# A change to a kernel

A Trainium2 kernel in raw Bass. Each change is traced through the code before it is run; then its result is given, and at the end why.

## The inputs

From the reference program:

~~~python
kernel_name = 'mk_gnn_resnorm_d4_gnn_r32_ef7bf1'
~~~

The reference program's inputs, by name, type and shape:

~~~text
x: float32 [3125, 64]
src: int32 [103125]
dst: int32 [103125]
edge_attr_32: float32 [103125, 32]
edge_type_16: int32 [103125]
edge_weight1: float32 [103125, 1]
L1_gnn_q1_w: float32 [64, 64]
L1_gnn_q1_b: float32 [64]
L1_gnn_k1_w: float32 [64, 64]
L1_gnn_k1_b: float32 [64]
L1_gnn_v1_w: float32 [64, 64]
L1_gnn_v1_b: float32 [64]
L1_gnn_e1_w: float32 [32, 64]
L1_gnn_s1_w: float32 [64, 64]
L1_gnn_s1_b: float32 [64]
L1_gnn_q2_w: float32 [64, 64]
L1_gnn_q2_b: float32 [64]
L1_gnn_k2_w: float32 [64, 64]
L1_gnn_k2_b: float32 [64]
L1_gnn_v2_w: float32 [64, 64]
L1_gnn_v2_b: float32 [64]
L1_gnn_e2_w: float32 [32, 64]
L1_gnn_s2_w: float32 [64, 64]
L1_gnn_s2_b: float32 [64]
L1_gnn_skip_w: float32 [128, 64]
L1_gnn_skip_b: float32 [64]
L2_gnn_weight: float32 [16, 64, 64]
L3_gnn_W1: float32 [3, 128, 64]
L3_gnn_b1: float32 [3, 64]
L3_gnn_W2: float32 [3, 64, 64]
L3_gnn_b2: float32 [3, 64]
~~~

## The kernel

This version passes the check below. Parts that the changes do not touch are left out, as marked.

~~~python
from contextlib import ExitStack
import numpy as np
import concourse.bass as bass
from concourse import mybir
N, D, E, DE, R = 3125, 64, 103125, 32, 16
P = 128
TC = 4
EC = TC * P
C = -(-E // EC)
C += C % 2
CH = C // 2
T = C * TC
# ... lines 13 to 17 left out
TB = -(-T // P)
UA = 2 * 4
GC = UA // 2
GT = GC * TC
NG = -(-C // GC)
NS = 2
LW = GC + 1
B = 4
PF = 2 * P + 1
GB = 4
GROUPS = [(b, min(GB, NB - b)) for b in range(0, NB, GB)]
G = len(GROUPS)
KA = D + DE + 1
U = 4
V = 2
BIG = 1e38
EPS = 1e-5
def gnn_kernel(nc, src, typ, wgt, dst_row, dst_prev, dst_tile, first, edge_t, x, W, out):
    f32, i32, bf16, f8 = mybir.dt.float32, mybir.dt.int32, mybir.dt.bfloat16, mybir.dt.float8e4
    u8 = mybir.dt.uint8
    ALU, ACT, AX = mybir.AluOpType, mybir.ActivationFunctionType, mybir.AxisListType
    SUM, ATT, REL, MAX = "sum", "att", "rel", "max"
    ROUNDS = [SUM, ATT, ATT, REL, MAX, MAX, MAX]
    NR = len(ROUNDS)
    def dram(name, shape, dt):
        return nc.dram_tensor(name, shape, dt).ap()
    srcs = [dram(f"src_table{r}", (NP * R if k == REL else NP, D), f32) for r, k in enumerate(ROUNDS)]
    width = [{ATT: KA, MAX: D}.get(k, 0) for k in ROUNDS]
    dsts = [dram(f"dst_table{r}", (NT, 3 * w), bf16) if w else None for r, w in enumerate(width)]
    onehots = dram("onehots", (C, P, EC), u8)
# ... lines 48 to 53 stand in the diff
        def sb(name, shape, dt=f32):
            return ctx.enter_context(nc.sbuf_tensor(name, shape, dt))
        def sem(name):
            return ctx.enter_context(nc.semaphore(name))
        ps = ctx.enter_context(nc.psum_tensor("ps", [P, 8, EC], f32))
# ... lines 59 to 80 left out
        src_i = sb("src_i", [P, T], i32)
# ... lines 82 to 115 left out
        idx = sb("idx", [P, U, 2 * TC], i32)
# ... lines 117 to 120 left out
        xe_a = edges_a[:, 0:UA * TC * KA].rearrange("p (u f) -> p u f", u=UA)
        idx_a = idx[:, :, :].rearrange("p u (h t) -> p (u h) t", h=2)
        sel = sb("sel", [P, U, 3 * EC], f8)
        win_sb = sb("win_sb", [P, U * 2 * TC * 3 * D // 2])
        win = win_sb[:, :].bitcast(bf16).rearrange("p (u f) -> p u f", u=U)
# ... lines 126 to 131 stand in the diff
        pen = sb("pen", [P, V, EC])
# ... lines 133 to 139 stand in the diff
        pens_sb = sb("pens_sb", [GT, NS, PF])
        tile_max = sb("tile_max", [GT, P])
# ... lines 142 to 148 stand in the diff
        run_in = sb("run_in", [1, GT])
# ... lines 150 to 162 stand in the diff
        chain_ps = ps[:, 4, :]
        score_t, first_ps, last_ps = chain_ps[0:GT, 0:P], chain_ps[0:1, P:P + GT], chain_ps[0:1, P + GT:P + 2 * GT]
        run_t = chain_ps[0:GT, P + 2 * GT:P + 2 * GT + 1]
        kept_ps = ps[0:KA, 5, 0:GT]
        weight_ps = ps[:, 5, GT:2 * GT]
# ... lines 168 to 174 left out
        zeros_stored = sem("zeros_stored")
        first_loaded = sem("first_loaded")
# ... lines 177 to 182 stand in the diff
        ids_turned = sem("ids_turned")
        ones_set = sem("ones_set")
# ... lines 185 to 231 left out
        kept = {}
        def shared(name, per_round):
            s_, before = kept.get(name) or (sem(name), 0)
            kept[name] = (s_, before + per_round)
            return Signal(s_, before)
        class Round:
            def __init__(self, r, kind):
# ... lines 239 to 245 stand in the diff
                self.hb_ready = shared("hb_ready", C_)
                if kind in (SUM, REL):
                    self.batch_ready = [shared(f"batch_ready_{h}", 16 * (1 + (kind == SUM)) * len(range(h * U, C, 2 * U)))
# ... lines 249 to 254 left out
                if kind == MAX:
                    self.pen_ready = shared("pen_ready", C_)
                    self.relu_ready = shared("relu_ready", C_)
                    self.lifted = shared("lifted", C_)
                if kind == ATT:
                    self.query_ready = shared("query_ready", C)
# ... lines 261 to 267 stand in the diff
                    self.seg_ready = shared("seg_ready", NG)
                    self.ends_turned = shared("ends_turned", NG)
                    self.run_carried = shared("run_carried", (NG - 1) // NS)
# ... lines 271 to 274 left out
                    self.kept_out = shared("kept_out", NG)
                    self.ref_ready = shared("ref_ready", NG)
# ... lines 277 to 287 stand in the diff
                    each = 2 if kind == MAX else 1
                    self.rows_ready = [shared(f"rows_ready_{s_}", 64 * each * len(range(s_, C_, U))) for s_ in range(U)]
                if kind == MAX:
# ... lines 291 to 297 stand in the diff
        rounds = [Round(r, k) for r, k in enumerate(ROUNDS)]
        def wait(eng, *pairs):
            found = []
            for s, value in pairs:
                if isinstance(value, int) and value <= 0:
                    continue
                if isinstance(s, Signal):
                    s, value = s.sem, value + s.before
                found.append((s, value if isinstance(value, int) else eng.to_reg(value)))
            if not all(isinstance(value, int) for _, value in found):
                eng.wait_ge(pool_pre, PRE_POOL)
            for s, value in found:
                eng.wait_ge(s, value)
        def sources_stored(q):
            if q.kind == REL:
                return [(q.src_stored[s], 16 * ((NB - s + V - 1) // V)) for s in range(V)]
            return [(q.src_stored[0], 16 * (G if q.r else 1))]
        def tables_stored(q):
            return sources_stored(q) + [(x, 16 * ((G - s + V - 1) // V)) for s, x in enumerate(q.dst_stored)]
        def chunks(eng, C, *stages, ring=U):
            lags = [lag for lag, _ in stages]
            head = max(lags) + ring
            def step(t, s, n):
                for lag, body in stages:
                    if not isinstance(t, int) or 0 <= t - lag < C:
                        body(t - lag, (s - lag) % ring, n + (s - lag) // ring)
            for t in range(head):
                step(t, t % ring, t // ring)
            loops = (C - head) // ring
            with eng.Fori(0, loops) as i:
                for k in range(head, head + ring):
                    step(ring * i + k, k % ring, i + k // ring)
            for t in range(head + loops * ring, C + max(lags)):
                step(t, t % ring, t // ring)
        def batch(c, s):
# ... lines 333 to 335 left out
            return s // U, m, slice(c, c + m) if isinstance(c, int) else bass.ds(c, m)
        def group(c, s, n):
# ... lines 338 to 345 stand in the diff
            return q.dve, PLACE[q.r]["dve"][g, name]
        def act_did(q, g, name):
# ... lines 348 to 352 left out
        def one(c):
            return slice(c, c + 1) if isinstance(c, int) else bass.ds(c, 1)
# ... lines 355 to 721 left out
        def _(sp):
# ... lines 723 to 770 left out
            sp.wait_ge(flags_made, 2)
            tile_flags = flags.rearrange("c (j e) -> (c j) e", e=P)
            sp.dma_start(tile_flags[0:whole * P, :].rearrange("(b p) e -> p b e", p=P),
# ... lines 774 to 779 stand in the diff
            sp.dma_start(pens[0:whole * P, :].rearrange("(b p) f -> p b f", p=P), tile_pens[:, 0:whole, :])\
                .then_inc(pens_stored, 16)
            sp.dma_start(pens[whole * P:T, :], tile_pens[0:T - whole * P, whole, :]).then_inc(pens_stored, 16)
            for q in rounds:
                r, k = q.r, q.kind
                kw = KA if k == ATT else D
                table = states[1] if k == ATT else states[0]
                def fetch_batch(c, s, n):
                    if not batch(c, s):
                        return
                    h, m, of = batch(c, s)
# ... lines 791 to 796 left out
                    wait(sp, (q.st_ready, c - U))
# ... lines 798 to 800 left out
                def fetch_edges(c, s, n):
                    wait(sp, (edge_turned, c - U + 1))
                    sp.dma_start(edge_in[:, s % U, :], edge_t[:, cols(c, EC)]).then_inc(edge_loaded[s % U], 16)
                def store_edges(c, s, n):
                    wait(sp, (edge_copied, c + 1))
                    sp.dma_start(edge_rows[cols(c, EC), :].rearrange("(j p) f -> p j f", p=P),
                                 edge_out[:, s % U, :].rearrange("p (j f) -> p j f", f=DE)).then_inc(edge_stored[s % U], 16)
                def fetch_near(c, s, n):
# ... lines 809 to 838 stand in the diff
                                 onehots.rearrange("(h c) p e -> c p h e", h=2)[one(c)]
                                 .rearrange("a p h e -> (a p) h e")).then_inc(q.in_ready[s].sem, 16)
                    for h in range(2):
                        sp.dma_start(sel[h * D:h * D + D, s, 2 * EC:].bitcast(u8),
                                     flags[one(c + h * CH)].to_broadcast([D, EC])).then_inc(q.in_ready[s].sem, 16)
                    fetch_windows(sp, q, c, s, 0)
                def store_onehots(c, s, n):
                    if not batch(c, s):
                        return
                    h, m, of = batch(c, s)
# ... lines 849 to 853 left out
                else:
                    if r == 1:
                        for h in range(2):
# ... lines 857 to 862 stand in the diff
                if k == SUM:
                    chunks(sp, q.steps, (0, fetch_batch), (0, fetch_edges), (3, store_edges), (U + 2, store_onehots),
                           ring=2 * U)
# ... lines 866 to 874 left out
        def _(pool):
# ... lines 876 to 899 left out
            for q in rounds:
                def gather(c, s, n):
                    wait(pool, *sources_stored(q), (q.idx_ready, c + 1), (q.turned, c - U + 1))
                    for j in range(q.per_step * TC):
                        pool.indirect_dma_start(rows[:, s, j * D:(j + 1) * D], None, srcs[q.r],
# ... lines 905 to 911 stand in the diff
                            .then_inc(q.rows_ready[s].sem, 16)
                if q.kind == ATT:
# ... lines 914 to 916 left out
                kw = KA if q.kind == ATT else D
                each, most, least = 16 * q.per_step, -(-q.steps // U), q.steps // U
                pool.wait_ge(ends_made, ENDS_MADE)
                for g, (b0, nb) in enumerate(GROUPS):
                    if g < G - 1 and q.r > 1:
# ... lines 922 to 930 stand in the diff
                            .then_inc(agg_ready[g], 16)
        @block.scalar
        def _(act):
            act.wait_ge(pool_pre, PRE_POOL)
            for l in range(2):
                act.wait_ge(pe_pre, 2 * l + 2)
                nc.scalar.activation(wqT[l][:, :], bank(0, l)[0:D, 0:D + 1], ACT.Copy).then_inc(act_pre, 1)
                nc.scalar.activation(wkebT[l][:, :], bank(0, l)[0:D, P:P + KA], ACT.Copy).then_inc(act_pre, 1)
            act.wait_ge(pe_pre, 6)
            for l in range(2):
                nc.scalar.activation(wquery[l][:, :], bank(1, l)[0:D + 1, 0:KA], ACT.Copy).then_inc(act_pre, 1)
            act.wait_ge(dve_pre, PRE_DEG)
            nc.scalar.activation(deg[:, :], deg[:, :], ACT.Sqrt).then_inc(act_pre, 1)
            for q in rounds:
                k = q.kind
                kw = KA if k == ATT else D
                def indices(c, s, n):
# ... lines 948 to 950 left out
                    wait(act, (q.rows_ready[s], 64 * q.per_step * n))
                    src_idx = rel_i if k == REL else src_i
                    if k == MAX:
                        nc.scalar.activation(idx[:, s, :].rearrange("p (j h) -> p h j", h=2),
                                             src_i[:, :].rearrange("p (h t) -> p h t", h=2)[:, :, cols(c, TC)],
                                             ACT.Copy).then_inc(q.idx_ready.sem, 1)
                        return
                    nc.scalar.activation(idx[:, s, 0:TC], src_idx[:, cols(c, TC)], ACT.Copy).then_inc(q.idx_ready.sem, 1)
                def penalty(c, s, n):
                    wait(act, (q.in_ready[s], 16 * (2 * TC + 3) * (n + 1)), (q.st_ready, c - V + 1))
                    nc.scalar.activation(pen[:, s % V, :], sel[:, s, 2 * EC:], ACT.Copy, scale=BIG, bias=-BIG)\
# ... lines 962 to 982 stand in the diff
                def kept(c, s, n):
                    if not group(c, s, n):
                        return
                    g, gs_, m = group(c, s, n)
# ... lines 987 to 994 stand in the diff
                    g, gs_, m = group(c, s, n)
# ... lines 996 to 1019 stand in the diff
                                         bias=b1[:, q.r - 4:q.r - 3]).then_inc(q.relu_ready.sem, 1)
# ... lines 1021 to 1026 stand in the diff
                                 hb[:, v, 0:TC * kw].rearrange("p (j f) -> p j f", f=kw))\
                        .then_inc(q.st_stored[v].sem, 16)
                def fetch_second(c, s, n):
                    wait(act, (q.turned, c - U + 1))
                    fetch_windows(act, q, c, s, 1)
                def store_pair(c, s, n):
                    wait(act, (q.hb_ready, c + 1))
                    of = hb[:, s, :].rearrange("p (j h f) -> p j h f", h=2, f=D)
                    for h in range(2):
# ... lines 1036 to 1042 stand in the diff
                        for h in range(2):
                            act.wait_ge(sel_stored[h], 16 * len(range(h * U, C, 2 * U)))
# ... lines 1045 to 1053 left out
        def _(pe):
# ... lines 1055 to 1073 left out
            for q in rounds:
# ... lines 1075 to 1082 left out
                def turn(c, s, n):
                    made = [(q.weighted, c + 1)] if k == REL else []
                    wait(pe, (q.rows_ready[s], 64 * (n + 1)), *made, (q.st_ready, c - V + 1))
                    for j in range(TC):
                        last = nc.tensor.matmul(bank(TURNED, s)[0:D, j * P:(j + 1) * P], rows[:, s, j * D:(j + 1) * D],
                                                ident[:, :], is_transpose=True, start=True, stop=True)
                    last.then_inc(q.turned.sem, 1)
                def turn_pair(c, s, n):
                    wait(pe, (q.rows_ready[s], 128 * (n + 1)), (q.in_ready[s], 16 * (2 * TC + 3) * (n + 1)),
                         (q.relu_ready, c - V + 1))
                    for j in range(TC):
# ... lines 1094 to 1096 left out
                        for h in range(2):
                            for i in range(3):
                                last = nc.tensor.matmul(bank(TURNED, s)[h * D:h * D + D, at_j],
                                                        win_pair(s, j, h)[:, i * D:(i + 1) * D],
                                                        sel[:, s, h * EC + j * P:h * EC + (j + 1) * P],
                                                        start=False, stop=i == 2)
# ... lines 1103 to 1112 stand in the diff
                    if not group(c, s, n):
                        return
                    g, gs_, m = group(c, s, n)
                    wait(pe, (q.scored, c + 1), (q.diff_ready, g))
                    nc.tensor.matmul(score_t[0:m, :], score[:, gs_, 0:m], ident[:, :], is_transpose=True,
                                     start=True, stop=True).then_inc(q.score_turned.sem, 1)
                def turn_ends(c, s, n):
                    if not group(c, s, n):
                        return
                    g, gs_, m = group(c, s, n)
                    wait(pe, (q.seg_ready, g + 1), (q.run_ready, 4 * g))
                    for o, e in ((first_ps, 0), (last_ps, P - 1)):
                        last = nc.tensor.matmul(o[:, 0:m], seg_max[0:m, e:e + 1], ident[0:m, 0:m],
                                                is_transpose=True, start=True, stop=True)
                    last.then_inc(q.ends_turned.sem, 1)
                def turn_run(c, s, n):
                    if not group(c, s, n):
                        return
                    g, gs_, m = group(c, s, n)
                    wait(pe, (q.run_ready, 4 * g + 3), (q.ref_ready, g))
                    nc.tensor.matmul(run_t[0:m, :], run_in[:, 0:m], ident[0:1, 0:1], is_transpose=True,
                                     start=True, stop=True).then_inc(q.run_turned.sem, 1)
                def spread_kept(c, s, n):
# ... lines 1136 to 1149 stand in the diff
                    wait(pe, (q.weighted, c + 1), (q.st_ready, c - V + 1))
                    for j in range(TC):
                        last = nc.tensor.matmul(bank(QUERY, s)[0:KA, j * P:(j + 1) * P],
                                                weighted[:, s % V, j * KA:(j + 1) * KA], ident[:, :],
                                                is_transpose=True, start=True, stop=True)
                    last.then_inc(q.turned.sem, 1)
                def lift(c, s, n):
                    wait(pe, (q.relu_ready, c + 1), (q.st_ready, c - V + 1))
                    nc.tensor.matmul(bank(QUERY, s), w2[:, q.r - 4, :], xe[:, s, :],
                                     start=True, stop=True).then_inc(q.lifted.sem, 1)
                def back(c, s, n):
                    wait(pe, (q.st_ready, c + 1), (q.hb_ready, c - V + 1))
                    w = P if k == MAX else kw
                    for j in range(TC):
                        last = nc.tensor.matmul(bank(BACK, s)[:, j * w:(j + 1) * w],
                                                st[0:w, s % V, j * P:(j + 1) * P], ident[0:w, 0:w],
                                                is_transpose=True, start=True, stop=True)
                    last.then_inc(q.back.sem, 1)
                if k == ATT:
                    chunks(pe, q.steps, (0, query), (2, turn_run), (1, turn_scores), (2, spread_kept), (2, turn_weights),
                           (LW, turn_weighted), (LW + 2, back), (1, turn_ends), ring=UA)
                elif k == MAX:
                    chunks(pe, q.steps, (0, turn_pair), (1, lift), (2, back))
                else:
                    chunks(pe, q.steps, *[(0, turn_edges)] * (k == SUM), (0, turn), (1, back))
                if k == MAX:
# ... lines 1176 to 1180 left out
        def _(dve):
# ... lines 1182 to 1268 left out
            nc.vector.tensor_copy(tile_last[0:T - whole * P, whole:whole + 1].unsqueeze(2),
                                  tile_dst[0:T - whole * P, whole:whole + 1, P - 1:P]).then_inc(rows_set, 1)
# ... lines 1271 to 1277 left out
                                        ALU.is_equal).then_inc(pens_made, 1)
            dve.wait_ge(pens_made, 6)
# ... lines 1280 to 1285 stand in the diff
            dve.wait_ge(rows_set, 3)
            nc.vector.tensor_tensor(row_pen[:, 1, 1:T], first_f[0:1, 1:T], last_row[:, 0:T - 1], ALU.is_equal)\
# ... lines 1288 to 1290 left out
            nc.vector.tensor_tensor(row_pen[:, 0, :], row_pen[:, 0, :], row_pen[:, 1, :], ALU.mult).then_inc(rows_set, 1)
            dve.wait_ge(rows_set, 6)
            nc.vector.tensor_scalar(row_pen[:, :, :], row_pen[:, :, :], BIG, -BIG, ALU.mult, ALU.add).then_inc(rows_set, 1)
            for q in rounds:
                k = q.kind
                kw = KA if k == ATT else D
                def scan(c, s, d0, d1, op0, op1):
                    wait(dve, (q.back, c - V + 1), (q.st_ready, c))
                    first_one = isinstance(c, int) and c == 0
                    w = P if k == MAX else kw
                    init = (0.0 if op1 == ALU.add else -BIG) if first_one else st[0:w, (s - 1) % V, EC - 1:EC]
                    nc.vector.tensor_tensor_scan(st[0:w, s % V, :], d0, d1, init, op0, op1).then_inc(q.st_ready.sem, 1)
# ... lines 1303 to 1310 left out
                def step_plain(c, s, n):
                    if k == SUM:
                        make_onehots(c, s, n)
                    if k == REL:
                        wait(dve, (q.rows_ready[s % U], 64 * (2 * n + s // U + 1)))
                        weighted = rows[:, s % U, 0:TC * D].rearrange("p (j f) -> p j f", f=D)
                        nc.vector.tensor_tensor(weighted, weighted,
                                                wgt_sb[:, cols(c, TC)].unsqueeze(2).to_broadcast([P, TC, D]),
                                                ALU.mult).then_inc(q.weighted.sem, 1)
                        wait(dve, (q.batch_ready[s // U], 16 * (n + 1)))
                    if k == MAX:
                        wait(dve, (q.lifted, c + 1), (q.pen_ready, c + 1))
                        scan(c, s, pen[:, s % V, :], bank(QUERY, s), ALU.add, ALU.max)
                    else:
# ... lines 1325 to 1332 stand in the diff
                    o = (s % GC) * TC
                    nc.vector.reduce_sum(score[:, s // GC, o:o + TC], prod[:, :].rearrange("p (j f) -> p j f", f=KA),
                                         axis=AX.X).then_inc(q.scored.sem, 1)
                def segments(c, s, n):
                    if not group(c, s, n):
                        return
                    g, gs_, m = group(c, s, n)
                    wait(dve, (q.score_turned, g + 1), (q.pens_ready[gs_], 16 * (n + 1)), (q.seg_ready, g))
                    nc.vector.tensor_tensor_scan(tile_max[0:m, :], pens_sb[0:m, gs_, P:2 * P], score_t[0:m, :], -BIG,
                                                 ALU.add, ALU.max).then_inc(q.scanned.sem, 1)
# ... lines 1343 to 1345 left out
                def running(c, s, n):
# ... lines 1347 to 1367 left out
                def differences(c, s, n):
                    if not group(c, s, n):
                        return
                    g, gs_, m = group(c, s, n)
                    wait(dve, (q.run_turned, g + 1), (q.diff_ready, g))
                    nc.vector.scalar_tensor_tensor(ref[0:m, :], pens_sb[0:m, gs_, 0:P], run_t[0:m, :], seg_max[0:m, :],
                                                   ALU.add, ALU.max).then_inc(q.ref_ready.sem, 1)
                    wait(dve, (q.ref_ready, g + 1), (q.weight_turned, g))
# ... lines 1376 to 1383 stand in the diff
                    nc.vector.memset(run[:, 0:1], -BIG).then_inc(ones_set, 1)
# ... lines 1385 to 1391 stand in the diff
                    wait(dve, (q.st_ready, q.steps))
                    nc.vector.tensor_copy(ended[:, :], st[0:D, (q.steps - 1) % V, EC - 1:EC].to_broadcast([D, P]))\
# ... lines 1394 to 1436 left out
~~~

## The check

Each version is built for the chip and then run in the instruction-level simulator with its race detector on. The run must end, and the outputs must be finite and agree with the reference within bounds. A version can fail by a data race, a semaphore race, a deadlock, NaN or inf, wrong values, a read of memory that it has not written, or a refusal by the build. The simulator fills memory that was never written with NaN and refuses most reads of bytes that still belong to an earlier tile. The race detector takes semaphore waits and drains, with what follows from them, as order. Queue order serves between TensorE's matmuls and transposes, except in the row-tile case below; on another engine it does not order a compute instruction's write after an earlier compute instruction's read, whatever the distance. It also counts as data races, when nothing orders them, two engines on one PSUM bank and 32-partition quadrant, reads included; two matmuls from different row tiles of one tiling mode into one bank and quadrant; and two Pool instructions in which different Q7 cores both read or both write the same 16 partitions, the cores being counted from each operand's start partition. A wait on an engine's compute instruction covers its earlier compute instructions. Most reads of SBUF or PSUM bytes last written under another tensor's name are refused, padding included.

## Change 1, to the kernel above

~~~diff
--- before.py
+++ after.py
@@ -48,6 +48,7 @@
     pens = dram("pens", (T, PF), f32)
     edge_rows = dram("edge_rows", (EP, DE), f32)
     flags = dram("flags", (C, EC), u8)
+    carries = dram("carries", (C, EC), f32)
     states = [dram("states_sum", (EP, D), f32), dram("states_att", (EP, KA), f32)]
     ctx = ExitStack()
     with ctx:
@@ -126,6 +127,8 @@
         edge_in = win_sb[0:DE, 0:U * EC].rearrange("p (u e) -> p u e", u=U)
         edge_out = win_sb[:, U * EC:U * EC + U * TC * DE].rearrange("p (u e) -> p u e", u=U)
         dst_b = sb("dst_b", [P, 2 * U, EC], i32)
+        decay = dst_b[0:KA, :, :].bitcast(f32).rearrange("p (g u) e -> p g u e", g=NS)
+        sel_a = sel[:, :, :].rearrange("p u e -> p (u e)")[:, 0:UA * EC].rearrange("p (u e) -> p u e", u=UA)
         tile_same = sb("tile_same", [P, TB, P], f8)
         near = edges_a[0:D, U * EC:U * EC + U * EC // 2].bitcast(f8)\
             .rearrange("p (u e) -> p u e", u=2 * U)
@@ -133,7 +136,6 @@
         tile_dst = pen[:, :, :].rearrange("p v e -> p (v e)")[:, 0:TB * P].bitcast(i32).rearrange("p (b e) -> p b e", b=TB)
         tile_prev = split3[:, :, :].rearrange("p v f -> p (v f)")[:, 0:2 * TB * P].bitcast(i32)\
             .rearrange("p (b e) -> p b e", b=TB)
-        decay = sb("decay", [KA, V, EC])
         prod = sb("prod", [P, TC * KA])
         weighted = sb("weighted", [P, V, TC * KA])
         score = sb("score", [P, NS, GT])
@@ -142,7 +144,6 @@
         seg_max = sb("seg_max", [GT, P])
         ref = sb("ref", [GT, P])
         weight_t = sb("weight_t", [GT, P])
-        weight = sb("weight", [P, NS, GT])
         row_pen = sb("row_pen", [1, 2, T])
         row_pens = sb("row_pens", [1, NS, 2, GT])
         run = sb("run", [1, 1 + NS * GT])
@@ -150,13 +151,14 @@
         run_ref = sb("run_ref", [1, GT])
         run_diff = sb("run_diff", [1, GT])
         kept_row = sb("kept_row", [1, GT])
-        kept_part = sb("kept_part", [KA, NS, GT])
         ones_row = sb("ones_row", [1, P])
         tile_last = sb("tile_last", [P, TB])
         last_row = sb("last_row", [1, T])
         tile_pens = rel_rows[:, :, :].rearrange("p v f -> p (v f)")[:, 0:TB * PF].rearrange("p (b f) -> p b f", b=TB)
         st = sb("st", [P, V, EC])
         hb = sb("hb", [P, U, EC])
+        hb_a = hb[:, :, :].rearrange("p u e -> p (u e)")[:, 0:U * TC * KA].rearrange("p (u f) -> p u f", u=U)
+        tile_carry = hb[:, 2:4, :].rearrange("p u e -> p (u e)")[:, 0:TB * P].rearrange("p (b e) -> p b e", b=TB)
         def bank(n, s):
             return ps[:, V * n + s % V, :]
         TURNED, QUERY, SCORE, BACK = range(4)
@@ -177,6 +179,8 @@
         tiles_loaded = sem("tiles_loaded")
         flags_made = sem("flags_made")
         flags_stored = sem("flags_stored")
+        carries_made = sem("carries_made")
+        carries_stored = sem("carries_stored")
         pens_made = sem("pens_made")
         pens_stored = sem("pens_stored")
         rows_set = sem("rows_set")
@@ -239,7 +243,7 @@
                 self.r, self.kind = r, kind
                 self.steps = CH if kind == MAX else C
                 C_ = self.steps
-                self.idx_ready = shared("idx_ready", C_)
+                self.idx_ready = shared("idx_ready", NG if kind == ATT else C_)
                 self.turned = shared("turned", C_)
                 self.st_ready = shared("st_ready", C_)
                 self.back = shared("back", C_)
@@ -261,7 +265,6 @@
                     self.prod_ready = shared("prod_ready", C)
                     self.scored = shared("scored", C)
                     self.weighted = shared("weighted_rows", C)
-                    self.decay_ready = shared("decay_ready", 2 * C)
                     self.row_pens_ready = shared("row_pens_ready", NG)
                     self.score_turned = shared("score_turned", NG)
                     self.scanned = shared("scanned", NG)
@@ -277,11 +280,11 @@
                     self.diff_ready = shared("diff_ready", NG)
                     self.weight_ready = shared("weight_ready", NG)
                     self.weight_turned = shared("weight_turned", NG)
-                    self.weight_out = shared("weight_out", NG)
                 if kind == ATT:
                     self.rows_ready = [shared(f"rows_ready_a{s_}", 16 * TC * len(range(s_, C, UA))) for s_ in range(UA)]
-                    self.edge_ready = [shared(f"edge_ready_a{s_}", 16 * len(range(s_, C, UA))) for s_ in range(UA)]
-                    self.in_ready = [shared(f"in_ready_a{s_}", 16 * (TC + 1) * len(range(s_, C, U))) for s_ in range(U)]
+                    self.edge_ready = [shared(f"edge_ready_a{s_}", 16 * len(range(2 * s_, C, UA))) for s_ in range(UA // 2)]
+                    self.in_ready = [shared(f"in_ready_a{s_}", 16 * TC * len(range(s_, C, U))) for s_ in range(U)]
+                    self.sel_ready = [shared(f"sel_ready_a{s_}", 16 * len(range(s_, NG, NS))) for s_ in range(NS)]
                     self.pens_ready = [shared(f"pens_ready_{s_}", 16 * len(range(s_, NG, NS))) for s_ in range(NS)]
                     self.near_ready = [shared(f"near_ready_{s_}", 16 * len(range(s_, NG, NS))) for s_ in range(NS)]
                 else:
@@ -291,7 +294,8 @@
                     self.in_ready = [shared(f"in_ready_{s_}", 16 * (2 * TC + 3) * len(range(s_, C_, U))) for s_ in range(U)]
                 uses = [(C_ - s_ + U - 1) // U for s_ in range(U)]
                 self.per_step = 2 if kind == MAX else 1
-                self.st_stored = [shared(f"st_stored_{s_}", 16 * self.per_step * uses[s_]) for s_ in range(U)]
+                self.pairs = range(1, U, 2) if kind == ATT else range(U)
+                self.st_stored = {s_: shared(f"st_stored_{s_}", 16 * self.per_step * uses[s_]) for s_ in self.pairs}
                 self.src_stored = [sem(f"src_stored_{r}_{s_}") for s_ in range(V if kind == REL else 1)]
                 self.dst_stored = [sem(f"dst_stored_{r}_{s_}") for s_ in range(V if width[r] else 0)]
                 self.dve, self.act, self.pe = (shared(f"node_{e}", len(PLACE[r][e])) for e in ("dve", "act", "pe"))
@@ -338,8 +342,8 @@
             if s % GC != GC - 1 and not (isinstance(c, int) and c == C - 1):
                 return None
             return n * NS + s // GC, s // GC, (s % GC + 1) * TC
-        def near_att(v, h):
-            return sel[0:KA, v, (1 + h) * EC:(2 + h) * EC]
+        def of_chunks(c, m, k=1):
+            return slice(c * k, (c + m) * k) if isinstance(c, int) else bass.ds(c * k, m * k)
         def cols(c, k=1):
             return slice(c * k, c * k + k) if isinstance(c, int) else bass.ds(c * k, k)
         def dve_did(q, g, name):
@@ -774,6 +778,11 @@
                          tile_same[:, 0:whole, :].bitcast(u8)).then_inc(flags_stored, 16)
             sp.dma_start(tile_flags[whole * P:T, :], tile_same[0:T - whole * P, whole, :].bitcast(u8))\
                 .then_inc(flags_stored, 16)
+            sp.wait_ge(carries_made, 2)
+            tile_rows = carries.rearrange("c (j e) -> (c j) e", e=P)
+            sp.dma_start(tile_rows[0:whole * P, :].rearrange("(b p) e -> p b e", p=P), tile_carry[:, 0:whole, :])\
+                .then_inc(carries_stored, 16)
+            sp.dma_start(tile_rows[whole * P:T, :], tile_carry[0:T - whole * P, whole, :]).then_inc(carries_stored, 16)
             sp.wait_ge(dve_pre, PRE_SCALED)
             sp.dma_start(srcs[0].rearrange("(b p) f -> p b f", p=P), zn[:, :, :]).then_inc(rounds[0].src_stored[0], 16)
             sp.wait_ge(pens_made, 8)
@@ -809,30 +818,30 @@
                     if s % GC:
                         return
                     gs_, m = s // GC, min(GC, C - c) if isinstance(c, int) else GC
-                    of = slice(c, c + m) if isinstance(c, int) else bass.ds(c, m)
-                    wait(sp, (q.decay_ready, 2 * (c - GC)))
-                    sp.dma_start(sel[:, 0:m, (1 + gs_) * EC:(2 + gs_) * EC].bitcast(u8),
-                                 flags[of, :].rearrange("(o u) e -> o u e", o=1).to_broadcast([P, m, EC]))\
+                    wait(sp, (q.st_ready, c - GC))
+                    sp.dma_start(decay[:, gs_, 0:m, :].rearrange("p u e -> p (u e)"),
+                                 carries[of_chunks(c, m), :].rearrange("(o u) e -> o (u e)", o=1).to_broadcast([KA, m * EC]))\
                         .then_inc(q.near_ready[gs_].sem, 16)
                 def fetch_att(c, s, n):
                     v = s % U
                     if s % GC == 0:
                         gs_, m = s // GC, min(GC, C - c) if isinstance(c, int) else GC
-                        tiles_of = slice(c * TC, (c + m) * TC) if isinstance(c, int) else bass.ds(c * TC, m * TC)
                         wait(sp, (q.ref_ready, n * NS + gs_ - NS + 1))
-                        sp.dma_start(pens_sb[0:m * TC, gs_, :], pens[tiles_of, :]).then_inc(q.pens_ready[gs_].sem, 16)
+                        sp.dma_start(pens_sb[0:m * TC, gs_, :], pens[of_chunks(c, m, TC), :]).then_inc(q.pens_ready[gs_].sem, 16)
                     wait(sp, (q.query_ready, c - U + 1))
-                    sp.dma_start(sel[:, v, 0:EC].bitcast(u8), onehots[one(c)].rearrange("a p e -> (a p) e"))\
-                        .then_inc(q.in_ready[v].sem, 16)
+                    if s % GC == 0:
+                        sp.dma_start(sel_a[:, s:s + m, :].bitcast(u8), onehots[of_chunks(c, m)].rearrange("u p e -> p u e"))\
+                            .then_inc(q.sel_ready[gs_].sem, 16)
                     _, begins = nc.values_load_multi_w_load_instructions(
                         first_i[0:1, cols(c, TC)], engines=[mybir.EngineType.SP],
                         skip_runtime_bounds_check_because="setup puts every edge's node in [0, N] and pads with N")
                     for j in range(TC):
                         sp.dma_start(win_att(v, j), dsts[r][bass.ds(begins[j], P), :]).then_inc(q.in_ready[v].sem, 16)
-                    wait(sp, (q.weighted, c - UA + 1))
-                    sp.dma_start(xe_a[:, s, :].rearrange("p (j f) -> p j f", f=KA)[:, :, D:D + DE],
-                                 edge_rows[cols(c, EC), :].rearrange("(j p) f -> p j f", p=P))\
-                        .then_inc(q.edge_ready[s].sem, 16)
+                    if s % 2 == 0:
+                        wait(sp, (q.weighted, c - UA + 2))
+                        sp.dma_start(xe_a[:, s:s + 2, :].rearrange("p u (j f) -> p (u j) f", f=KA)[:, :, D:D + DE],
+                                     edge_rows[of_chunks(c, 2, EC), :].rearrange("(k p) f -> p k f", p=P))\
+                            .then_inc(q.edge_ready[s // 2].sem, 16)
                 def fetch_pair(c, s, n):
                     wait(sp, (q.pen_ready, c - U + 1), (q.turned, c - U + 1))
                     sp.dma_start(sel[:, s, 0:2 * EC].bitcast(u8).rearrange("p (h e) -> p h e", h=2),
@@ -857,6 +866,7 @@
                             sp.wait_ge(sel_stored[h], 16 * len(range(h * U, C, 2 * U)))
                         sp.wait_ge(zeros_stored, 16 * sum(w > 0 for w in width))
                         sp.wait_ge(pens_stored, 32)
+                        sp.wait_ge(carries_stored, 32)
                         for s in range(U):
                             sp.wait_ge(edge_stored[s], 16 * len(range(s, C, U)))
                     wait(sp, *tables_stored(q))
@@ -905,7 +915,7 @@
                                                 bass.IndirectOffsetOnAxis(ap=idx[:, s, j:j + 1], axis=0))\
                             .then_inc(q.rows_ready[s].sem, 16)
                 def gather_att(c, s, n):
-                    wait(pool, *sources_stored(q), (q.idx_ready, c + 1), (q.weighted, c - UA + 1))
+                    wait(pool, *sources_stored(q), (q.idx_ready, n * NS + s // GC + 1), (q.weighted, c - UA + 1))
                     for j in range(TC):
                         pool.indirect_dma_start(xe_a[:, s, j * KA:j * KA + D], None, srcs[q.r],
                                                 bass.IndirectOffsetOnAxis(ap=idx_a[:, s, j:j + 1], axis=0))\
@@ -922,9 +932,9 @@
                         ends = [nc.values_load(group_ends[P - 1:P, int(q.kind == MAX), e:e + 1],
                                                engines=[mybir.EngineType.Pool], min_val=each, max_val=each * m)
                                 for e, m in ((g, most), (G - 1 + g, least))]
-                        wait(pool, *[(q.st_stored[s], ends[0] if s < q.steps % U else ends[1]) for s in range(U)])
+                        wait(pool, *[(q.st_stored[s], ends[0] if s < q.steps % U else ends[1]) for s in q.pairs])
                     elif g == G - 1 or not g:
-                        wait(pool, *[(q.st_stored[s], each * ((q.steps - s + U - 1) // U)) for s in range(U)])
+                        wait(pool, *[(q.st_stored[s], each * ((q.steps - s + U - 1) // U)) for s in q.pairs])
                     for b in range(b0, b0 + nb):
                         pool.indirect_dma_start(agg[:, b, 0:kw], None, states[1] if q.kind == ATT else states[0],
                                                 bass.IndirectOffsetOnAxis(ap=last_i[:, b:b + 1], axis=0))\
@@ -962,21 +972,22 @@
                         .then_inc(q.pen_ready.sem, 1)
                 def states_out(c, s, n):
                     v, m = s % U, (n * (UA // U) + s // U if k == ATT else n)
-                    wait(act, (q.back, c + 1), (q.st_stored[v], 16 * q.per_step * m))
+                    wait(act, (q.back, c + 1), (q.st_stored[v | 1 if k == ATT else v], 16 * q.per_step * m))
                     if k == MAX:
                         nc.scalar.activation(hb[:, s, :], bank(BACK, s), ACT.Copy).then_inc(q.hb_ready.sem, 1)
                         return
-                    nc.scalar.activation(hb[:, v, 0:TC * kw], bank(BACK, s)[:, 0:TC * kw], ACT.Copy)\
-                        .then_inc(q.hb_ready.sem, 1)
+                    nc.scalar.activation(hb_a[:, v, :] if k == ATT else hb[:, v, 0:TC * kw], bank(BACK, s)[:, 0:TC * kw],
+                                         ACT.Copy).then_inc(q.hb_ready.sem, 1)
                 def edges_back(c, s, n):
                     wait(act, (edge_turned, c + 1), (edge_stored[s], 16 * n))
                     nc.scalar.activation(edge_out[:, s, :], bank(QUERY, s)[:, 0:TC * DE], ACT.Copy).then_inc(edge_copied, 1)
                 def indices_att(c, s, n):
-                    wait(act, (q.rows_ready[s], 16 * TC * n))
-                    nc.scalar.activation(idx_a[:, s, :], src_i[:, cols(c, TC)], ACT.Copy).then_inc(q.idx_ready.sem, 1)
                     if s % GC == 0:
                         gs_, tiles_n = s // GC, min(GT, T - c * TC) if isinstance(c, int) else GT
                         tiles_of = slice(c * TC, c * TC + tiles_n) if isinstance(c, int) else bass.ds(c * TC, GT)
+                        wait(act, (q.scored, c - GC))
+                        nc.scalar.activation(idx[:, :, :].rearrange("p u k -> p (u k)")[:, s * TC:s * TC + tiles_n],
+                                             src_i[:, tiles_of], ACT.Copy).then_inc(q.idx_ready.sem, 1)
                         wait(act, (q.run_ready, 4 * (n * NS + gs_ - NS + 1)))
                         nc.scalar.activation(row_pens[:, gs_, :, 0:tiles_n], row_pen[:, :, tiles_of], ACT.Copy)\
                             .then_inc(q.row_pens_ready.sem, 1)
@@ -987,8 +998,9 @@
                     wait(act, (q.run_ready, 4 * (g + 1)), (q.kept_spread, g))
                     nc.scalar.activation(kept_row[:, 0:m], run_diff[:, 0:m], ACT.Exp, scale=float(D) ** -0.5)\
                         .then_inc(q.kept_ready.sem, 1)
-                    wait(act, (q.kept_spread, g + 1))
-                    nc.scalar.activation(kept_part[:, gs_, 0:m], kept_ps[:, 0:m], ACT.Copy).then_inc(q.kept_out.sem, 1)
+                    wait(act, (q.kept_spread, g + 1), (q.near_ready[gs_], 16 * (n + 1)))
+                    starts = decay[:, gs_, :, :].rearrange("p u (j e) -> p (u j) e", e=P)[:, 0:m, 0:1]
+                    nc.scalar.activation(starts, kept_ps[:, 0:m].unsqueeze(2), ACT.Copy).then_inc(q.kept_out.sem, 1)
                 def weights(c, s, n):
                     if not group(c, s, n):
                         return
@@ -996,24 +1008,6 @@
                     wait(act, (q.diff_ready, g + 1))
                     nc.scalar.activation(weight_t[0:m, :], weight_t[0:m, :], ACT.Exp, scale=float(D) ** -0.5)\
                         .then_inc(q.weight_ready.sem, 1)
-                    wait(act, (q.weight_turned, g + 1), (q.weighted, GC * (g - NS + 1)))
-                    nc.scalar.activation(weight[:, gs_, 0:m], weight_ps[:, 0:m], ACT.Copy).then_inc(q.weight_out.sem, 1)
-                def weigh(c, s, n):
-                    gs_, o = s // GC, (s % GC) * TC
-                    wait(act, (q.weight_out, n * NS + gs_ + 1), (q.turned, c - V + 1))
-                    for j in range(TC):
-                        last = nc.scalar.activation(weighted[:, s % V, j * KA:(j + 1) * KA],
-                                                    xe_a[:, s, j * KA:(j + 1) * KA], ACT.Copy,
-                                                    scale=weight[:, gs_, o + j:o + j + 1])
-                    last.then_inc(q.weighted.sem, 1)
-                def decays(c, s, n):
-                    gs_, o = s // GC, (s % GC) * TC
-                    to = decay[:, s % V, :].rearrange("p (j e) -> p j e", e=P)
-                    wait(act, (q.near_ready[gs_], 16 * (n + 1)), (q.kept_out, n * NS + gs_ + 1), (q.st_ready, c - V + 1))
-                    nc.scalar.activation(to[:, :, 1:P], near_att(s % U, gs_).rearrange("p (j e) -> p j e", e=P)[:, :, 1:P],
-                                         ACT.Copy).then_inc(q.decay_ready.sem, 1)
-                    nc.scalar.activation(to[:, :, 0:1], kept_part[:, gs_, o:o + TC].unsqueeze(2), ACT.Copy)\
-                        .then_inc(q.decay_ready.sem, 1)
                 def features(c, s, n):
                     wait(act, (q.turned, c + 1), (q.lifted, c - U + 1))
                     nc.scalar.activation(xe[:, s, :], bank(TURNED, s), ACT.Relu,
@@ -1021,6 +1015,13 @@
                 table = states[1] if k == ATT else states[0]
                 def store_states(c, s, n):
                     v = s % U
+                    if k == ATT:
+                        if s % 2:
+                            wait(act, (q.hb_ready, c + 1))
+                            act.dma_start(table[of_chunks(c - 1, 2, EC), :].rearrange("(k p) f -> p k f", p=P),
+                                          hb_a[:, v - 1:v + 1, :].rearrange("p u (j f) -> p (u j) f", f=KA))\
+                                .then_inc(q.st_stored[v].sem, 16)
+                        return
                     wait(act, (q.hb_ready, c + 1))
                     e = slice(c * EC, (c + 1) * EC) if isinstance(c, int) else bass.ds(c * EC, EC)
                     act.dma_start(table[e, :].rearrange("(j p) f -> p j f", p=P),
@@ -1036,7 +1037,7 @@
                         act.dma_start(states[0][edges(c, h), :].rearrange("(j p) f -> p j f", p=P), of[:, :, h, :])\
                             .then_inc(q.st_stored[s].sem, 16)
                 if k == ATT:
-                    chunks(act, q.steps, (B + 2, kept), (B + 2, weights), (B + LW, weigh), (B + LW, decays), (0, indices_att),
+                    chunks(act, q.steps, (B + 2, kept), (B + 2, weights), (0, indices_att),
                            (B + LW + 3, states_out), (B + LW + 4, store_states), ring=UA)
                 elif k == MAX:
                     if q.r == 4:
@@ -1103,10 +1104,11 @@
                     last.then_inc(q.turned.sem, 1)
                 def query(c, s, n):
                     v = s % U
-                    wait(pe, (q.in_ready[v], 16 * (TC + 1) * (n * (UA // U) + s // U + 1)), (q.prod_ready, c - V + 1))
+                    wait(pe, (q.in_ready[v], 16 * TC * (n * (UA // U) + s // U + 1)), (q.sel_ready[s // GC], 16 * (n + 1)),
+                         (q.prod_ready, c - V + 1))
                     for j in range(TC):
                         for i in range(3):
-                            last = nc.tensor.matmul(bank(TURNED, s)[:, j * KA:(j + 1) * KA], sel[:, v, j * P:(j + 1) * P],
+                            last = nc.tensor.matmul(bank(TURNED, s)[:, j * KA:(j + 1) * KA], sel_a[:, s, j * P:(j + 1) * P],
                                                     win_att(v, j)[:, i * KA:(i + 1) * KA], start=i == 0, stop=i == 2)
                     last.then_inc(q.query_ready.sem, 1)
                 def turn_scores(c, s, n):
@@ -1136,14 +1138,14 @@
                     if not group(c, s, n):
                         return
                     g, gs_, m = group(c, s, n)
-                    wait(pe, (q.kept_ready, g + 1), (q.weight_out, g))
+                    wait(pe, (q.kept_ready, g + 1), (q.kept_out, g))
                     nc.tensor.matmul(kept_ps[:, 0:m], ones_row[:, 0:KA], kept_row[:, 0:m],
                                      start=True, stop=True).then_inc(q.kept_spread.sem, 1)
                 def turn_weights(c, s, n):
                     if not group(c, s, n):
                         return
                     g, gs_, m = group(c, s, n)
-                    wait(pe, (q.weight_ready, g + 1), (q.kept_out, g + 1))
+                    wait(pe, (q.weight_ready, g + 1), (q.kept_out, g + 1), (q.weighted, GC * g))
                     nc.tensor.matmul(weight_ps[:, 0:m], weight_t[0:m, :], ident[0:m, 0:m],
                                      is_transpose=True, start=True, stop=True).then_inc(q.weight_turned.sem, 1)
                 def turn_weighted(c, s, n):
@@ -1280,6 +1282,9 @@
             for m, b in ((P, slice(0, whole)), (T - whole * P, slice(whole, whole + 1))):
                 nc.vector.tensor_scalar(tile_pens[0:m, b, :], tile_pens[0:m, b, :], BIG, -BIG, ALU.mult, ALU.add)\
                     .then_inc(pens_made, 1)
+            dve.wait_ge(flags_made, 2)
+            for m, b in ((P, slice(0, whole)), (T - whole * P, slice(whole, whole + 1))):
+                nc.vector.tensor_copy(tile_carry[0:m, b, :], tile_same[0:m, b, :]).then_inc(carries_made, 1)
             dve.wait_ge(ids_turned, 1)
             nc.vector.tensor_copy(last_row[:, :], last_ids[:, 0:T]).then_inc(rows_set, 1)
             nc.vector.memset(row_pen[:, 1, 0:1], 0.0).then_inc(rows_set, 1)
@@ -1325,8 +1330,8 @@
                         wait(dve, (q.turned, c + 1))
                         scan(c, s, near[:, s, :], bank(TURNED, s)[0:D, :], ALU.mult, ALU.add)
                 def product(c, s, n):
-                    wait(dve, (q.query_ready, c + 1), (q.rows_ready[s], 16 * TC * (n + 1)), (q.edge_ready[s], 16 * (n + 1)),
-                         (q.scored, c))
+                    wait(dve, (q.query_ready, c + 1), (q.rows_ready[s], 16 * TC * (n + 1)),
+                         (q.edge_ready[s // 2], 16 * (n + 1)), (q.scored, c))
                     nc.vector.tensor_tensor(prod[:, :], bank(TURNED, s)[:, 0:TC * KA], xe_a[:, s, :], ALU.mult)\
                         .then_inc(q.prod_ready.sem, 1)
                     wait(dve, (q.prod_ready, c + 1))
@@ -1376,8 +1381,15 @@
                     nc.vector.tensor_tensor(weight_t[0:m, :], score_t[0:m, :], ref[0:m, :], ALU.subtract)\
                         .then_inc(q.diff_ready.sem, 1)
                 def accumulate(c, s, n):
-                    wait(dve, (q.turned, c + 1), (q.decay_ready, 2 * (c + 1)))
-                    scan(c, s, decay[:, s % V, :], bank(QUERY, s)[0:KA, :], ALU.mult, ALU.add)
+                    wait(dve, (q.turned, c + 1), (q.kept_out, n * NS + s // GC + 1))
+                    scan(c, s, decay[:, s // GC, s % GC, :], bank(QUERY, s)[0:KA, :], ALU.mult, ALU.add)
+                def weigh(c, s, n):
+                    o = (s % GC) * TC
+                    wait(dve, (q.weight_turned, n * NS + s // GC + 1), (q.turned, c - V + 1))
+                    nc.vector.tensor_tensor(weighted[:, s % V, :].rearrange("p (j f) -> p j f", f=KA),
+                                            xe_a[:, s, :].rearrange("p (j f) -> p j f", f=KA),
+                                            weight_ps[:, o:o + TC].unsqueeze(2).to_broadcast([P, TC, KA]), ALU.mult)\
+                        .then_inc(q.weighted.sem, 1)
                 if q.r == 1:
                     nc.vector.memset(xe_a.rearrange("p u (j f) -> p (u j) f", f=KA)[:, :, KA - 1:KA], 1.0)\
                         .then_inc(ones_set, 1)
@@ -1385,7 +1397,7 @@
                     dve.wait_ge(ones_set, 2)
                 if k == ATT:
                     chunks(dve, q.steps, (2, differences), (0, product), (1, segments), (LW + 1, accumulate),
-                           (1, running), ring=UA)
+                           (1, running), (LW, weigh), ring=UA)
                 else:
                     chunks(dve, q.steps, (0, step_plain), ring=U if k == MAX else 2 * U)
                 if k == MAX:
~~~

### Trace

1. Hunks in order.
- DRAM `carries` (C, EC).
- `decay` becomes a view of `dst_b`, and `sel_a` a flat view of `sel`. The old `decay`, `weight` and `kept_part` go.
- `hb_a` and `tile_carry` become views of `hb`.
- Semaphores `carries_made` and `carries_stored`.
- `idx_ready` per group; `decay_ready` and `weight_out` removed; `edge_ready` per pair, new `sel_ready`; `st_stored` only on odd slots in ATT.
- `of_chunks` replaces `near_att`.
- SP stores carries; the near, onehot and edge fetches are batched; a carries wait at r == 1.
- Pool waits on `idx_ready` per group and on `q.pairs`.
- ACT: `states_out`, `indices_att`, `kept`, paired stores; `weigh` and `decays` removed.
- PE: waits of `query`, `spread_kept` and `turn_weights`.
- DVE: carry copies, `product`, `accumulate`, new `weigh`, stage list.

2. Constants: C = 202, CH = 101, T = 808, TB = 7, NG = 51, UA = 8, GC = 4, GT = 16, LW = 5, KA = 97. Group 50 holds only chunks 200 and 201. With the 128-row tile blocks implied by T, six are whole and 40 rows remain.

3. Is the `sel_a` ring sound? `sel` has 4*1536 = 6144 bytes per partition and `sel_a` takes 4096. A group fetch at s = 0 or 4 writes slots s..s+3. Its wait `(q.query_ready, c - U + 1)` at c = 8 is 5, so queries 0..4 are done and slots 0..3 are free. `query` waits for `sel_ready[s // GC]` at 16*(n+1), and slot 0 receives 26 fetches, matching 26 even groups. Closed.

4. Edge pairs: c = 8 waits `weighted` for 2, so chunks 0 and 1 are finished; `product` waits `edge_ready[s // 2]` for 16*(n+1). Indices: the wait `(q.scored, c - GC)` at c = 8 is 4. `product` for chunks 0..3 waited on their rows, so the gathers no longer need `idx` slots 0..3. Both close.

5. Decay: `fetch_near` at c = 8 waits `st_ready` for 4, so scans 0..3 have released `gs_` = 0. `kept` waits `near_ready`, overwrites element 0 of each tile, and `accumulate` waits `kept_out`. The last group gives g = 50, n = 25, m = 8 tiles and 16*26 on slot 0, which agrees. For the SUM contents of `dst_b`, SP's r == 1 wait on all `sel_stored` follows the one-hots made from it. Closed.

6. Paired stores: `hb_a[:, v - 1:v + 1]` is two contiguous 388-element rows viewed as eight tiles of 97, and `of_chunks(c - 1, 2, EC)` is 1024 rows. `states_out` at c = 4 waits `st_stored[1]` for 16, which covers slots 0 and 1. 202 is even, so no chunk is left alone. Closed.

7. Who protects `tile_carry` while SP reads it? It is `hb[:, 2:4, :]` flattened to 896 elements: all of slot 2 and the first 384 elements of slot 3. The DVE writes it and increments `carries_made`; SP waits for 2 and starts two reads ending in `.then_inc(carries_stored, 16)`. The next writer is SUM's `states_out`: c = 2 writes `hb[:, 2, 0:256]`, c = 3 writes `hb[:, 3, 0:256]`.

8. Does ACT learn that those reads finished? Its write waits `(q.back, 3)` and `st_stored[2]` for 0, which is skipped. `carries_stored` is a new semaphore, and its only wait in the diff is SP's at r == 1, after SUM's work. The chain to `back` goes through `src_stored`, which belongs to a later SP transfer. The Trainium skill on DMA engines says completion is not FIFO per issuing engine, so this later completion does not establish the earlier source read's completion across all its SDMA engines. The overlap on partitions 0..127 of `hb` slots 2 and 3 is therefore unordered.

9. Does bank 5 keep its order after `weight_out` goes? `spread_kept(g)` writes `kept_ps`, while DVE `weigh` reads `weight_ps` in the same bank and quadrants. For a middle group g, PE at t = 4g+4 runs `turn_weighted(4g-1)`, which waits `weighted` for 4g; `spread_kept(g)` comes at t = 4g+5. This implicit wait closes full groups.

10. At the last group `spread_kept(50)` moves to t = 201+2 = 203. By t = 202 PE has only run `turn_weighted(197)`, which waits `weighted` for 198. `spread_kept` itself waits `kept_ready` 51 and `kept_out` 50. The first follows `running(50)` on DVE at t = 202. `weigh(198)` and `weigh(199)` come at t = 203 and 204, after it. They need `weight_turned` 50, already met. Nothing orders the read of `weigh(198)` with PE's write to bank 5. The Trainium skill on PSUM gives the collision by bank and quadrant, so distinct columns do not help.

11. Is progress also lost there? `turn_weights(50)` at PE t = 203 waits `weighted` for GC*50 = 200. DVE finishes `weigh(198)`, making 199. At DVE t = 204, `accumulate(198)` comes ahead of `weigh(199)` and waits `turned` for 199. That increment belongs to `turn_weighted(198)`, issued on PE after `turn_weights(50)`. PE needs 200 and DVE needs 199 from each other, so the ATT round hangs at its tail. In middle groups PE has issued the corresponding turn two steps earlier, so the cycle does not appear.

12. Operand check on new `weigh`: one SBUF tensor and one PSUM tensor, output in SBUF, all on VectorE; legal. Source and destination each hold 4*97 elements, with four weights broadcast. The carry copies read `tile_same` after `flags_made` 2 and write all rows later stored.

13. Ranking: the `hb` overlap is met in round 0, and the bank-5 overlap occurs just before the certain hang at the end of round 1. The detector judges missing order rather than actual overlap in time, so the forecast is a data race first. The hang is the rival if races are reported only after a finished run or if transfer queue order is accepted.

Verdict before the run: it fails with a data race (chance of passing: 3 in 100).

### Result

The version deadlocked.

~~~text
DeadlockException: Deadlock detected!
simulate(): machine quiescent with 7 timeline(s) still parked — deadlock:
  Core 0: DVE waits for PE, PE waits for DVE.
  The program has branches, so an instruction said to be still to come may never run.
  Core 0: DVE is stuck at I-17313 (EventSemaphore, just before kernel.py:1362): ends_turned (Sem176) is 1 and must be >= 2. PE I-12304 (Matmult, kernel.py:1127) would add 1, but comes 11 instructions after I-12291, where PE is stuck; 12 more instructions would add to it.
  Core 0: PE is stuck at I-12291 (EventSemaphore, just before kernel.py:1154): weighted_rows (Sem171) is 3 and must be >= 4. DVE I-17324 (TensorTensor, kernel.py:1389) would add 1, but comes 7 instructions after I-17313, where DVE is stuck; 48 more instructions would add to it.
  Core 0: SP is stuck at I-761 (DMACopy, kernel.py:842): weighted_rows (Sem171) is 3 and must be >= 4. DVE I-17324 (TensorTensor, kernel.py:1389) would add 1, but comes 7 instructions after I-17313, where DVE is stuck; 48 more instructions would add to it.
  Core 0: PL is stuck at I-4343 (RegisterMove, just before kernel.py:920): weighted_rows (Sem171) is 3 and must be >= 4. DVE I-17324 (TensorTensor, kernel.py:1389) would add 1, but comes 7 instructions after I-17313, where DVE is stuck; 48 more instructions would add to it.
  Core 0: ACT is stuck at I-7548 (Activation, kernel.py:992): run_ready (Sem178) is 4 and must be >= 8. DVE I-17315 (TensorScalarPtr, kernel.py:1362) would add 1, but comes 2 instructions after I-17313, where DVE is stuck; 51 more instructions would add to it.
~~~

## Trying a fix

DVE stops in `running(7)`, which needs `ends_turned` 2. PE would give it in `turn_ends(7)`, but stops earlier in the same step, t = 8, at `turn_weighted(3)`, which needs `weighted` 4. DVE's `weigh(3)` stands at t = 8 too, behind `running`. The new stage list, `(1, running), (LW, weigh)`, closes this ring; SP, Pool and ACT only wait behind it. This repair puts `weigh` ahead of `running`, and also ahead of `accumulate`, which cures the tail hang of step 11. Moving `turn_ends` forward would leave that one. Two faults of the same change are mended as well: step 8's `hb` overlap needs `carries_stored` on ACT, and step 10's bank 5 overlap needs `weighted` GC * g in `spread_kept`.

~~~diff
--- before.py
+++ after.py
@@ -973,4 +973,6 @@
                 def states_out(c, s, n):
                     v, m = s % U, (n * (UA // U) + s // U if k == ATT else n)
+                    if k == SUM and isinstance(c, int) and c == 0:
+                        act.wait_ge(carries_stored, 32)
                     wait(act, (q.back, c + 1), (q.st_stored[v | 1 if k == ATT else v], 16 * q.per_step * m))
                     if k == MAX:
@@ -1139,5 +1141,5 @@
                         return
                     g, gs_, m = group(c, s, n)
-                    wait(pe, (q.kept_ready, g + 1), (q.kept_out, g))
+                    wait(pe, (q.kept_ready, g + 1), (q.kept_out, g), (q.weighted, GC * g))
                     nc.tensor.matmul(kept_ps[:, 0:m], ones_row[:, 0:KA], kept_row[:, 0:m],
                                      start=True, stop=True).then_inc(q.kept_spread.sem, 1)
@@ -1397,6 +1399,6 @@
                     dve.wait_ge(ones_set, 2)
                 if k == ATT:
-                    chunks(dve, q.steps, (2, differences), (0, product), (1, segments), (LW + 1, accumulate),
-                           (1, running), (LW, weigh), ring=UA)
+                    chunks(dve, q.steps, (2, differences), (0, product), (1, segments), (LW, weigh),
+                           (LW + 1, accumulate), (1, running), ring=UA)
                 else:
                     chunks(dve, q.steps, (0, step_plain), ring=U if k == MAX else 2 * U)
~~~

At t = 8 `weigh(3)` needs only `weight_turned` 1 and `turned` 2, both from earlier PE steps, so `turn_ends(7)` is reached. At the tail `weigh(199)` needs `turned` 198, given at PE t = 202, so `spread_kept(50)` and `turn_weights(50)` can see 200. ACT's wait on 32 follows transfers that SP issues before the round's sources. The risk is in left-out lines: the lag of `fetch_near`, or an older order that passed through the removed ACT stages. Chance of passing: 80 in 100.

The patched version passed the check.

The pass confirms that the ring and any later hang are gone; the patched version was not run on a chip. The patch cures the fault and keeps the change. No hunk was tested alone. "needs `carries_stored` on ACT" is doubtful: SP's later `srcs[0]` store likely uses all 16 engines, so its count already orders the carry reads, and that wait is surplus order. In `turn_weights` the `weighted` wait is now redundant. The forecast rested in part on left-out lines, such as the lag of `fetch_near` and the body of `running`; only the pass, not the printed code, speaks for them.

## Why change 1 failed

The rule that decides the case comes from the printed stage lists and the message: each engine runs its list in order, so a wait also holds back every stage listed behind it. Before the change `weigh` ran on ACT, so a DVE stopped in `running` did not hold it back and PE could go on to `turn_ends`. A chip would hang too (not run): the Trainium skill on debugging hangs names unsatisfiable semaphore waits as a cause.

The trace in hindsight. Step 9 holds as order but stopped short, and the fault was missed there. It named PE's `turn_weighted(4g-1)` waiting `weighted` for 4g at t = 4g+4 and used that wait as protection, without asking whether DVE could meet it. For g = 1 it is the stuck wait. The printed lists, `(1, running), (LW, weigh)` against `(LW, turn_weighted)` and `(1, turn_ends)`, showed it; the body of `running` is left out, but `ends_turned` is there to feed it.

Step 11's tail hang is sound on the lines, and its remark on middle groups holds for that cycle alone; it did not look for the other one, between `running` and `turn_weighted`. Steps 10 and 11 name gaps that the patched version closes; neither was reached in the failing run.

Step 8 is doubtful. It looked for data completion, but the carry transfers only read `hb`. Within one ring a later packet's write comes after an earlier packet's read, and the later `srcs[0]` store on SP's queue likely uses all 16 engines, so its full count would cover those reads on the way to `back`. The patched version has the extra wait, so its pass does not decide the point.

Step 13 ranked a race first wrongly: its `hb` race is this doubtful one, and its bank-5 race and its hang both lie at the tail of round 1, past the stop at t = 8 of that round.

To carry over. When a stage moves to another engine's in-order list, pair that list with each partner's, at the first steps where the lagged stages are active and again at the tail, and follow each wait to its producer and to the waits listed ahead of that producer. A producer may stand behind a wait on the partner; it hangs if that chain leads back to a wait already on it, or ends at one that cannot be met. A wait that serves as protection must also be one that can be met.
